# A change to a kernel

A Trainium2 kernel in raw Bass for eight cores. Each change is traced through the code before it is run; then its result is given, and at the end why.

## The inputs

The reference program's inputs, by name, type and shape, before any split over the cores:

~~~text
dense_ctx: float32 [512, 16]
ids: int32 [512, 64]
tbl_0: float32 [12500, 16]
tbl_1: float32 [1000, 16]
tbl_2: float32 [1000, 16]
tbl_3: float32 [125000, 16]
tbl_4: float32 [12500, 16]
tbl_5: float32 [1250, 16]
tbl_6: float32 [12500, 16]
tbl_7: float32 [125000, 16]
tbl_8: float32 [1000, 16]
tbl_9: float32 [1250, 16]
tbl_10: float32 [125000, 16]
tbl_11: float32 [12500, 16]
tbl_12: float32 [1250, 16]
tbl_13: float32 [125000, 16]
tbl_14: float32 [1250, 16]
tbl_15: float32 [1000, 16]
tbl_16: float32 [1250, 16]
tbl_17: float32 [1250, 16]
tbl_18: float32 [12500, 16]
tbl_19: float32 [1000, 16]
tbl_20: float32 [12500, 16]
tbl_21: float32 [12500, 16]
tbl_22: float32 [12500, 16]
tbl_23: float32 [125000, 16]
tbl_24: float32 [1250, 16]
tbl_25: float32 [12500, 16]
tbl_26: float32 [125000, 16]
tbl_27: float32 [1000, 16]
tbl_28: float32 [1250, 16]
tbl_29: float32 [1000, 16]
tbl_30: float32 [125000, 16]
tbl_31: float32 [1250, 16]
tbl_32: float32 [125000, 16]
tbl_33: float32 [12500, 16]
tbl_34: float32 [125000, 16]
tbl_35: float32 [1000, 16]
tbl_36: float32 [1250, 16]
tbl_37: float32 [1000, 16]
tbl_38: float32 [12500, 16]
tbl_39: float32 [12500, 16]
tbl_40: float32 [1250, 16]
tbl_41: float32 [125000, 16]
tbl_42: float32 [125000, 16]
tbl_43: float32 [12500, 16]
tbl_44: float32 [1250, 16]
tbl_45: float32 [1000, 16]
tbl_46: float32 [12500, 16]
tbl_47: float32 [125000, 16]
tbl_48: float32 [12500, 16]
tbl_49: float32 [1000, 16]
tbl_50: float32 [125000, 16]
tbl_51: float32 [12500, 16]
tbl_52: float32 [12500, 16]
tbl_53: float32 [1000, 16]
tbl_54: float32 [12500, 16]
tbl_55: float32 [1250, 16]
tbl_56: float32 [1000, 16]
tbl_57: float32 [1000, 16]
tbl_58: float32 [1000, 16]
tbl_59: float32 [1250, 16]
tbl_60: float32 [12500, 16]
tbl_61: float32 [1250, 16]
tbl_62: float32 [1250, 16]
tbl_63: float32 [1000, 16]
W_top1: float32 [400, 512]
b_top1: float32 [512]
W_top2: float32 [512, 256]
b_top2: float32 [256]
W_top3: float32 [256, 1]
L0_rec_W0: float32 [4096, 128]
L0_rec_W1: float32 [8192, 128]
L0_rec_W2: float32 [8192, 128]
~~~

## The kernel

This version passes the check below.

~~~python
from contextlib import ExitStack
import numpy as np
import concourse.bass as bass
from concourse import mybir
ALU = mybir.AluOpType
ACT = mybir.ActivationFunctionType
AX = mybir.AxisListType
F32 = mybir.dt.float32
F32R = mybir.dt.float32r
I32 = mybir.dt.int32
CORES = 8
P = 128
B = 512
S = B // CORES
F = 64
D = 16
N = 128
TS = P // D
TILES = S // TS
H1, H2 = 512, 256
BLOCK = 32
GROUPS = [[0], [1], [2, 3], [4, 5], [6, 7]]
NG = len(GROUPS)
GROUP_OF = {t: g for g, tiles in enumerate(GROUPS) for t in tiles}
WIDE = max(len(tiles) for tiles in GROUPS) * P
WIDTH = [len(tiles) * P for tiles in GROUPS]
LOOKUPS = [len(tiles) * TS // 2 for tiles in GROUPS]
LOOKUP0 = [sum(LOOKUPS[:g]) for g in range(NG)]
TURN = 4
NT0 = BLOCK // 2 + 1
WARMUP = 7
TURN_LEAD = 2
TURNED = [1, 2, 3, 4, 8, 12, 16]
ZBUFS = 9
ZHBUFS = 4
SPLIT = [
    [],
    [],
    [16],
    [9, 10, 11, 12, 13, 14, 15, 16],
    [0, 2, 3, 6, 7, 8, 9, 10, 11, 12, 13, 14, 15, 16],
]
POOL_PRODUCTS = [[] for _ in GROUPS]
SPLITS = [(g, n) for g in range(NG) for n in SPLIT[g]]
SPLIT_INDEX = {gn: e for e, gn in enumerate(SPLITS)}
Z_INDEX = {}
for g in range(NG):
    for n in range(NT0):
        Z_INDEX[g, n] = sum((n in POOL_PRODUCTS[g]) == (m in POOL_PRODUCTS[h]) for h, m in Z_INDEX)
POOL_Z = [sum(len(POOL_PRODUCTS[h]) for h in range(g)) for g in range(NG + 1)]
DVE_Z = [g * NT0 - POOL_Z[g] for g in range(NG + 1)]
QUAD = 4
QUADS = F // QUAD
SLOTS = TILES * QUADS
YBANKS = 5
TMPS = 4
ROLES = [
    "DDFPPDPVPDPPDVPD",
    "FPDPPVPDPDPVPDPD",
    "FDPDPVPDPDPDPDPD",
    "FDPDPVPDPDPDPDPD",
    "FDPDPVPDPDPDPDPD",
    "FDPDPVPDPDPDPDPD",
    "FDPDPDPDPDPDPDDD",
    "FPPDPDPDPDVDVVDD",
]
ROLE = "".join(ROLES)
FIRST_D = [t * QUADS + ROLES[t].index("D") for t in range(TILES)]
ADD_LAG = 3
CHUNKS = 8
CH = F // CHUNKS
AHEAD = 3
WHOLE_QUADS = 11
EARLY = -1
HIGH_AT = [-1, -1, -1, -1, -1, 0, 7, 9]
LOW_AT = [-1, -1, 0, 3, 1, 6, 9, 11]
HIGH_ORDER = sorted(range(CHUNKS), key=lambda c: HIGH_AT[c])
LOW_ORDER = sorted(range(CHUNKS), key=lambda c: LOW_AT[c])
HIGH0_AFTER = 3
BASE1_AT = 0
PRODUCTS0_AFTER = 7
W0_SUM1_AFTER = 6
def spread(g, head, tail):
    first, last = GROUPS[g - 1][0] * QUADS + head, (GROUPS[g - 1][-1] + 1) * QUADS - tail
    return [first + j * (last - first) // (STEPS - 1) for j in range(STEPS)]
LO_LAG, L0_LAG = 2, 5
STEPS = NT0 + L0_LAG
HEAD = [None, 5, 1, 5, 0]
TAIL = [None, 5, 5, 5, 5]
STEP_SLOT = [None] + [spread(g, HEAD[g], TAIL[g]) for g in range(1, NG)]
POOL_LEAD = 2
POOL_PRODUCTS_AT = {}
for g in range(1, NG):
    for n in POOL_PRODUCTS[g]:
        POOL_PRODUCTS_AT.setdefault(STEP_SLOT[g][n] - POOL_LEAD, []).append((g, n))
W0_HI_SLOT, W0_LO_SLOT = 22, 25
HALVES = 5
HALVES_SLOT = [None] + [GROUPS[g][0] * QUADS - HALVES for g in range(1, NG)]
XT_AT = [None, 4, 1, 5, 0]
XT_SLOT = [None] + [GROUPS[g - 1][0] * QUADS + XT_AT[g] for g in range(1, NG)]
FOLD_SLOTS = [7, 8, 9, 10]
H1_SLOT = 11
G_SLOT = 13
BD_SLOT = 12
SH = S // 2
LIN1_BEFORE = 1
H1_BEFORE = 0
L2_FROM = 126
L2_STEP = 5
COLS = P // SH
LOOKUP_FROM = {2: 0, 3: 12, 4: 30}
LOOKUP_SLOT = {}
for g in LOOKUP_FROM:
    for k in range(LOOKUPS[g]):
        LOOKUP_SLOT.setdefault(LOOKUP_FROM[g] + k, []).append((g, k))
EARLY_LOOKUPS = [(g, k) for g in range(NG) if g not in LOOKUP_FROM for k in range(LOOKUPS[g])]
def acc_ops():
    ops = [(k, 0, k) for k in range(SLOTS) if ROLE[k] == "D"]
    ops += [(v_slot(k), 1, k) for k in range(SLOTS) if ROLE[k] == "V"]
    return [k for _, _, k in sorted(ops)]
def v_slot(k):
    return min(k + ADD_LAG, (k // QUADS + 1) * QUADS - 1)
ACC_INDEX = {k: e for e, k in enumerate(acc_ops())}
ACT_QUADS = [k for k in range(SLOTS) if ROLE[k] != "D"]
ACT_INDEX = {k: e for e, k in enumerate(ACT_QUADS)}
SECOND = [t * QUADS + ROLES[t].index("P") for t in range(TILES)]
POOL_QUADS = [k for k in range(SLOTS) if ROLE[k] == "P" and k not in SECOND]
CHAIN = {k: sum(m // QUADS == k // QUADS and m < k for m in POOL_QUADS) % 2 for k in POOL_QUADS}
CHAIN_INDEX = {k: sum(m < k and CHAIN[m] == CHAIN[k] for m in POOL_QUADS) for k in POOL_QUADS}
TMP_QUADS = [k for k in range(SLOTS) if ROLE[k] in "PV" and k not in SECOND]
TMP_INDEX = {k: e for e, k in enumerate(TMP_QUADS)}
CHUNKS_AT = {}
for c in range(CHUNKS):
    CHUNKS_AT.setdefault(min(k for k in range(WHOLE_QUADS, 2 * QUADS) if k % QUADS * QUAD // CH == c), []).append(c)
L2_FIELDS = {s: range(min(F, (s - L2_FROM) * L2_STEP), min(F, (s - L2_FROM + 1) * L2_STEP)) for s in range(L2_FROM, SLOTS)}
L2_LATE = range(min(F, max(0, SLOTS - L2_FROM) * L2_STEP), F)
W2_SLOT, W2_STEP = 34, 3
def accs_by(t):
    return sum(k < t * QUADS for k in ACC_INDEX)
def adds_by(t, chain):
    return sum(k < t * QUADS and CHAIN[k] == chain for k in POOL_QUADS)
def acts_by(t):
    return sum(k < t * QUADS for k in ACT_QUADS)
def tower(nc, tables, ids, mask, mask2, eye, eye2, eye4, w0a, w0b, w1, w2, dense, wt1, wt1d, bt1, wt2, bt2, wt3, y):
    with ExitStack() as ctx:
        def sb(name, shape, dt=F32):
            return ctx.enter_context(nc.sbuf_tensor(name, shape, dt))
        def psum(name, shape):
            return ctx.enter_context(nc.psum_tensor(name, shape, F32))
        def sem(name):
            return ctx.enter_context(nc.semaphore(name))
        ids_sb = sb("ids_sb", [P, S // 2 + 1], I32)
        idx = sb("idx", [P, S // 2], I32)
        raw = sb("raw", [P, S // 2, D])
        ident = sb("ident", [P, P])
        ident2 = sb("ident2", [P, S])
        ident4 = sb("ident4", [P, SH])
        ones = sb("ones", [1, S])
        mask_sb = sb("mask_sb", [P, TS])
        half_mask = sb("half_mask", [P, TS // 2])
        xa = sb("xa", [P, 2, WIDE])
        xb = sb("xb", [P, 2, WIDE])
        xa_turned = sb("xa_turned", [P, TURN - 1, WIDE])
        xb_turned = sb("xb_turned", [P, TURN, WIDE])
        w0 = sb("w0", [P, NT0, N])
        w0_hi = sb("w0_hi", [P, NT0, N], F32R)
        w0_lo = sb("w0_lo", [P, NT0, N], F32R)
        w1_hi = sb("w1_hi", [P, F * N], F32R)
        w1_lo = sb("w1_lo", [P, F * N], F32R)
        w2_sb = sb("w2_sb", [P, F, N])
        gbuf = sb("gbuf", [P, F, S])
        z = sb("z", [P, ZBUFS, WIDE])
        z_hi = sb("z_hi", [P, ZHBUFS, WIDE], F32R)
        z_lo = sb("z_lo", [P, ZHBUFS, WIDE], F32R)
        h0_hi = sb("h0_hi", [P, 2, WIDE], F32R)
        h0_lo = sb("h0_lo", [P, 2, WIDE], F32R)
        xs = sb("xs", [P, TILES, F])
        xs_hi = sb("xs_hi", [P, TILES, F], F32R)
        xs_lo = sb("xs_lo", [P, TILES, F], F32R)
        bd_hi = sb("bd_hi", [P, 2, TS // 2, F], F32R)
        bd_lo = sb("bd_lo", [P, 2, TS // 2, F], F32R)
        acc_d = sb("acc_d", [P, 2, QUAD * N])
        acc_p = sb("acc_p", [P, 2, 2, QUAD * N])
        tmp = sb("tmp", [P, TMPS, QUAD * N])
        h1 = sb("h1", [P, 2, N])
        h1_hi = sb("h1_hi", [P, 2, N], F32R)
        h1_lo = sb("h1_lo", [P, 2, N], F32R)
        h0sum = sb("h0sum", [P, S])
        h1sum = sb("h1sum", [P, S])
        h0_whole = sb("h0_whole", [P, P])
        h2sum = sb("h2sum", [P, S])
        dense_t = sb("dense_t", [D, S])
        bt1_sb = sb("bt1_sb", [P, H1 // P])
        y_half = sb("y_half", [P, 1])
        y_sb = sb("y_sb", [1, S])
        yq = psum("yq", [P, YBANKS, QUAD * N])
        l0bank = psum("l0bank", [P, 512])
        gx = psum("gx", [P, 512])
        small = psum("small", [P, 512])
        ids_in = sem("ids_in")
        idx_ready = sem("idx_ready")
        lookups_issued = sem("lookups_issued")
        warmup_ready = sem("warmup_ready")
        ones_ready = sem("ones_ready")
        looked_up = [sem(f"looked_up{g}") for g in range(NG)]
        consts_in = sem("consts_in")
        w0_in = [sem("w0_in0"), sem("w0_in1")]
        w0_sum0, w0_sum1 = sem("w0_sum0"), sem("w0_sum1")
        w0_hi_ready = sem("w0_hi_ready")
        w0_lo_ready = sem("w0_lo_ready")
        w1_in = [sem(f"w1_in{c}") for c in range(CHUNKS)]
        w1_hi_ready = sem("w1_hi_ready")
        w1_lo_ready = sem("w1_lo_ready")
        w2_in = sem("w2_in")
        top_in = sem("top_in")
        base_act = sem("base_act")
        base1_act = sem("base1_act")
        base_dve = sem("base_dve")
        base_in = [None, None] + [sem(f"base_in{g}") for g in range(2, NG)]
        turned = sem("turned")
        z_ready = sem("z_ready")
        z_pool = sem("z_pool")
        z_used = sem("z_used")
        z_hi_ready = sem("z_hi_ready")
        z_lo_ready = sem("z_lo_ready")
        h0_whole_ready = sem("h0_whole_ready")
        h0_hi_ready = sem("h0_hi_ready")
        h0_lo_ready = sem("h0_lo_ready")
        h0_summed = sem("h0_summed")
        xt_ready = sem("xt_ready")
        xs_ready = sem("xs_ready")
        xs_hi_ready = sem("xs_hi_ready")
        xs_lo_ready = sem("xs_lo_ready")
        h1_hi_ready = sem("h1_hi_ready")
        h1_lo_ready = sem("h1_lo_ready")
        y_ready = sem("y_ready")
        act_quad = sem("act_quad")
        acc_half = sem("acc_half")
        pool_add = [sem("pool_add0"), sem("pool_add1")]
        fold = sem("fold")
        bd_ready = sem("bd_ready")
        g_ready = sem("g_ready")
        g_taken = sem("g_taken")
        l2_ready = sem("l2_ready")
        h2part_ready = sem("h2part_ready")
        h2turned = sem("h2turned")
        h2sum_ready = sem("h2sum_ready")
        lin1 = sem("lin1")
        hid1_act = sem("hid1_act")
        hid1_dve = sem("hid1_dve")
        lin2 = sem("lin2")
        y_half_ready = sem("y_half_ready")
        lin3 = sem("lin3")
        y_in_sbuf = sem("y_in_sbuf")
        y_out = sem("y_out")
        stage = [w2_sb[:, c * CH:(c + 1) * CH, :] for c in range(CHUNKS)]
        w0b_sb = gbuf[:].rearrange("p i s -> p (i s)")[:, 0:(NT0 - 2) * N].rearrange("p (t n) -> p t n", n=N)
        w0_flat, z_flat = w0[:].rearrange("p t n -> p (t n)"), z[:].rearrange("p b c -> p (b c)")
        wt1_sb = w0_flat[:, 0:3 * H1].rearrange("p (k f) -> p k f", f=H1)
        wt1d_sb = w0_flat[0:D, 3 * H1:4 * H1]
        wt2_sb, wt3_sb, hid1, hid2, h2part = (
            z_flat[:, a:b].rearrange("p (k f) -> p k f", f=f) for a, b, f in
            ((0, 1024, H2), (1024, 1152, P), (1152, 1408, S), (1408, 1536, P), (1536, 1792, N)))
        wt3_sb, hid2 = wt3_sb[:, 0, :], hid2[:, 0, :]
        bt2_sb = z_flat[0:1, 1792:1792 + H2]
        W0_PARTS = [(1, 6), (6, NT0 - 1)]
        l0acc, xt = l0bank[:, 0:WIDE], l0bank[:, WIDE:]
        g_halves = [gx[:, 0:TS // 2 * F], small[:, 512 - TS // 2 * F:]]
        l2_out = [l0bank[:, 0:N], gx[:, 0:N]]
        h2_out, lin2_out, y_out_bank = yq[:, YBANKS - 1, 0:S], small[:, 0:P], gx[0:1, 0:S]
        top_loads = [(wt1_sb, wt1), (wt1d_sb, wt1d), (wt2_sb, wt2), (bt1_sb[:], bt1), (bt2_sb, bt2),
                     (wt3_sb[0:S, :], wt3[0:1, :].to_broadcast([S, P])), (wt3_sb[S:P, :], wt3[1:2, :].to_broadcast([S, P])),
                     (dense_t[:], dense), (ident2[:], eye2), (ident4[:], eye4)]
        TOP_LOADED = 16 * len(top_loads)
        block = ctx.enter_context(nc.Block())
        def raw_cols(g, rows):
            k = LOOKUP0[g]
            return raw[rows, k:k + LOOKUPS[g], :].rearrange("p k d -> p (k d)")
        def base_pieces(g):
            half, buf = WIDTH[g] // 2, g % 2
            pieces = []
            for h in range(2):
                cols, r0 = slice(h * half, (h + 1) * half), h * F
                pieces += [(xa[0:F, buf, cols], raw_cols(g, slice(r0, r0 + F))),
                           (xb[0:F, buf, cols], raw_cols(g, slice(r0, r0 + F))),
                           (xa[F:P, buf, cols], raw_cols(g, slice(r0, r0 + F))),
                           (xb[F:F + BLOCK, buf, cols], raw_cols(g, slice(r0 + BLOCK, r0 + F))),
                           (xb[F + BLOCK:P, buf, cols], raw_cols(g, slice(r0, r0 + BLOCK)))]
            return pieces
        def wait_product(engine, g, n):
            if n in POOL_PRODUCTS[g]:
                engine.wait_ge(z_pool, Z_INDEX[g, n] + 1)
            else:
                engine.wait_ge(z_ready, Z_INDEX[g, n] + 1)
        def make_product(engine, nc_engine, g, n, done):
            a, b = (0, TURN) if n == NT0 - 1 else (n // TURN, n % TURN)
            cols, zi = slice(0, WIDTH[g]), g * NT0 + n
            if n > 0 or g > 0:
                engine.wait_ge(turned, g * len(TURNED) + sum(m <= n for m in TURNED))
            if zi >= ZBUFS:
                engine.wait_ge(z_used, zi - ZBUFS + 1)
            in_a = xa_turned[:, a - 1, cols] if a else xa[:, g % 2, cols]
            in_b = xb_turned[:, b - 1, cols] if b else xb[:, g % 2, cols]
            nc_engine.tensor_tensor(z[:, zi % ZBUFS, cols], in_a, in_b, ALU.mult).then_inc(done, 1)
        def wait_base(engine, g):
            if g == 0:
                engine.wait_ge(base_act, 5)
                engine.wait_ge(base_dve, 5)
            elif g == 1:
                engine.wait_ge(base1_act, 10)
            else:
                engine.wait_ge(base_in[g], 16 * 10)
        def every_other_pair(ap, odd):
            return ap.rearrange("p (a b m) n -> p a b (m n)", b=2, m=2)[:, :, odd, :]
        def quads(sl):
            return sl.rearrange("p (m n) -> p m n", n=N)
        @block.sync
        def _(sp):
            sp.dma_start(ids_sb[:], ids).then_inc(ids_in, 16)
            for part, (a, b) in enumerate(W0_PARTS):
                first, last = (0 if part == 0 else a), (b if part == 0 else NT0)
                sp.dma_start(w0[:, first:last, :], w0a[:, first:last, :]).then_inc(w0_in[part], 16)
                sp.dma_start(w0b_sb[:, a - 1:b - 1, :], w0b[:, a - 1:b - 1, :]).then_inc(w0_in[part], 16)
            sp.dma_start(ident[:], eye).then_inc(consts_in, 16)
            sp.dma_start(mask_sb[:], mask).then_inc(consts_in, 16)
            sp.dma_start(half_mask[:], mask2).then_inc(consts_in, 16)
            sp.wait_ge(lookups_issued, 1)
            for c in range(CHUNKS):
                if c >= AHEAD:
                    sp.wait_ge(w1_in[c - AHEAD], 16)
                sp.dma_start(stage[c], w1[:, c * CH:(c + 1) * CH, :]).then_inc(w1_in[c], 16)
            def bring_base(g):
                sp.wait_ge(looked_up[g], 16 * LOOKUPS[g])
                sp.wait_ge(z_ready, DVE_Z[g - 1])
                if POOL_Z[g - 1] > 0:
                    sp.wait_ge(z_pool, POOL_Z[g - 1])
                sp.wait_ge(xt_ready, g - 1)
                for out, in_ in base_pieces(g):
                    sp.dma_start(out, in_).then_inc(base_in[g], 16)
            bring_base(2)
            sp.wait_ge(y_ready, WHOLE_QUADS)
            sp.wait_ge(w1_hi_ready, CHUNKS)
            sp.wait_ge(w1_lo_ready, len(LOW_ORDER))
            bring_base(3)
            for e, c in enumerate(range(0, F, CH)):
                sp.wait_ge(y_ready, W2_SLOT + e * W2_STEP)
                for odd in range(2):
                    sp.dma_start(every_other_pair(w2_sb[:, c:c + CH, :], odd), every_other_pair(w2[:, c:c + CH, :], odd)).then_inc(w2_in, 16)
            bring_base(4)
            sp.wait_ge(z_used, NG * NT0)
            for out, in_ in top_loads:
                sp.dma_start(out, in_).then_inc(top_in, 16)
            sp.wait_ge(y_in_sbuf, 1)
            sp.dma_start(y, y_sb[:]).then_inc(y_out, 16)
            sp.wait_ge(y_out, 16)
        @block.gpsimd
        def _(pool):
            def lookup(g, k):
                col = LOOKUP0[g] + k
                nc.gpsimd.indirect_dma_start(out=raw[:, col, :], out_offset=None, in_=tables,
                                             in_offset=bass.IndirectOffsetOnAxis(ap=idx[:, col:col + 1], axis=0)
                                             ).then_inc(looked_up[g], 16)
            def block_diagonal(t):
                g = GROUP_OF[t]
                pool.wait_ge(xs_ready, g + 1)
                pool.wait_ge(xs_hi_ready, g + 1)
                if t == GROUPS[g][0]:
                    tiles = slice(t, t + len(GROUPS[g]))
                    nc.gpsimd.tensor_tensor(xs_lo[:, tiles, :], xs[:, tiles, :], xs_hi[:, tiles, :].bitcast(F32),
                                            ALU.subtract).then_inc(xs_lo_ready, 1)
                if t >= 2:
                    pool.wait_ge(g_ready, t - 1)
                pool.wait_ge(xs_lo_ready, g + 1)
                for out, in_ in ((bd_hi, xs_hi), (bd_lo, xs_lo)):
                    nc.gpsimd.tensor_tensor(out[:, t % 2], in_[:, t:t + 1, :].bitcast(F32).to_broadcast([P, TS // 2, F]),
                                            half_mask[:].unsqueeze(2).to_broadcast([P, TS // 2, F]), ALU.mult).then_inc(bd_ready, 1)
            def add(k):
                t = k // QUADS
                chain = CHAIN[k]
                pool.wait_ge(act_quad, ACT_INDEX[k] + 1)
                if CHAIN_INDEX[k] > 0:
                    pool.wait_ge(pool_add[chain], 16 * CHAIN_INDEX[k])
                nc.gpsimd.dma_start(acc_p[:, t % 2, chain, :], tmp[:, TMP_INDEX[k] % TMPS, :], accum_op=ALU.add
                                    ).then_inc(pool_add[chain], 16)
            def w0_sum_second():
                a, b = W0_PARTS[1]
                pool.wait_ge(w0_in[1], 32)
                nc.gpsimd.tensor_tensor(w0[:, a:b, :], w0[:, a:b, :], w0b_sb[:, a - 1:b - 1, :], ALU.add).then_inc(w0_sum1, 1)
            pool.wait_ge(ids_in, 16)
            nc.gpsimd.tensor_tensor(idx[:], ids_sb[:, 0:S // 2], ids_sb[:, S // 2:].to_broadcast([P, S // 2]), ALU.add).then_inc(idx_ready, 1)
            pool.wait_ge(idx_ready, 1)
            for n, (g, k) in enumerate(EARLY_LOOKUPS):
                if n == LOOKUPS[0]:
                    nc.gpsimd.memset(y_sb[:], 0.0).then_inc(lookups_issued, 1)
                if n == W0_SUM1_AFTER:
                    w0_sum_second()
                if n == PRODUCTS0_AFTER:
                    for m in POOL_PRODUCTS[0]:
                        if m == POOL_PRODUCTS[0][0]:
                            wait_base(pool, 0)
                        make_product(pool, nc.gpsimd, 0, m, z_pool)
                lookup(g, k)
            pool.wait_ge(consts_in, 16 * 3)
            for s in range(SLOTS):
                if s % QUADS == BD_SLOT:
                    block_diagonal(s // QUADS)
                for g, n in POOL_PRODUCTS_AT.get(s, ()):
                    if n == POOL_PRODUCTS[g][0]:
                        wait_base(pool, g)
                    make_product(pool, nc.gpsimd, g, n, z_pool)
                for g, k in LOOKUP_SLOT.get(s, ()):
                    lookup(g, k)
                if s in CHAIN:
                    add(s)
            for g in range(NG):
                pool.wait_ge(looked_up[g], 16 * LOOKUPS[g])
        @block.scalar
        def _(act):
            def copy(out, in_, done):
                nc.scalar.activation(out, in_, ACT.Copy).then_inc(done, 1)
            def w1_high(c):
                act.wait_ge(w1_in[c], 16)
                copy(w1_hi[:, c * CH * N:(c + 1) * CH * N], stage[c].rearrange("p i n -> p (i n)"), w1_hi_ready)
            def high(g):
                act.wait_ge(z_used, (g + 1) * NT0)
                if g >= 2:
                    act.wait_ge(y_ready, (GROUPS[g - 2][-1] + 1) * QUADS)
                copy(h0_hi[:, g % 2, 0:WIDTH[g]], l0acc[:, 0:WIDTH[g]], h0_hi_ready)
            def x_out(g):
                act.wait_ge(xt_ready, g + 1)
                n = len(GROUPS[g])
                tiles, x = slice(GROUPS[g][0], GROUPS[g][0] + n), xt[:, 0:n * F].rearrange("p (t i) -> p t i", i=F)
                copy(xs[:, tiles, :], x, xs_ready)
                act.wait_ge(xs_ready, g + 1)
                copy(xs_hi[:, tiles, :], xs[:, tiles, :], xs_hi_ready)
            def z_high(g, n):
                i = SPLIT_INDEX[g, n]
                wait_product(act, g, n)
                if i >= ZHBUFS:
                    act.wait_ge(z_used, SPLITS[i - ZHBUFS][0] * NT0 + SPLITS[i - ZHBUFS][1] + 1)
                copy(z_hi[:, i % ZHBUFS, 0:WIDTH[g]], z[:, (g * NT0 + n) % ZBUFS, 0:WIDTH[g]], z_hi_ready)
            def scale(k):
                t, q = k // QUADS, k % QUADS
                if ROLE[k] == "F" or k == SECOND[t]:
                    act.wait_ge(xs_ready, GROUP_OF[t] + 1)
                    if t >= 2:
                        act.wait_ge(fold, 4 * (t - 2) + 2)
                    out = acc_p[:, t % 2, 0 if ROLE[k] == "F" else 1, :]
                else:
                    m = TMP_INDEX[k]
                    if m >= TMPS:
                        before = TMP_QUADS[m - TMPS]
                        if ROLE[before] == "P":
                            act.wait_ge(pool_add[CHAIN[before]], 16 * (CHAIN_INDEX[before] + 1))
                        else:
                            act.wait_ge(acc_half, 2 * ACC_INDEX[before] + 2)
                    out = tmp[:, m % TMPS, :]
                act.wait_ge(y_ready, k + 1)
                for m in range(QUAD):
                    i = q * QUAD + m
                    ins = nc.scalar.activation(out[:, m * N:(m + 1) * N], yq[:, k % YBANKS, m * N:(m + 1) * N], ACT.Copy,
                                               scale=xs[:, t, i:i + 1])
                ins.then_inc(act_quad, 1)
            def g_out(t):
                act.wait_ge(g_ready, t + 1)
                for half in range(2):
                    s0 = t * TS + half * TS // 2
                    copy(gbuf[:, :, s0:s0 + TS // 2].rearrange("p i s -> p s i"), g_halves[half].rearrange("p (s i) -> p s i", i=F),
                         g_taken)
            def h1_high(t):
                act.wait_ge(fold, 4 * t + 4)
                if t >= 2:
                    act.wait_ge(g_ready, t - 1)
                copy(h1_hi[:, t % 2, :], h1[:, t % 2, :], h1_hi_ready)
            act.wait_ge(looked_up[0], 16 * LOOKUPS[0])
            for out, in_ in base_pieces(0)[1::2]:
                copy(out, in_, base_act)
            x_out(0)
            for e, c in enumerate(HIGH_ORDER):
                if e == HIGH0_AFTER:
                    act.wait_ge(z_used, NT0)
                    copy(h0_whole[:], l0acc[:, 0:P], h0_whole_ready)
                    high(0)
                if HIGH_AT[c] == EARLY:
                    w1_high(c)
            for s in range(SLOTS):
                t, q = s // QUADS, s % QUADS
                for c in HIGH_ORDER:
                    if HIGH_AT[c] == s:
                        w1_high(c)
                if s == BASE1_AT:
                    act.wait_ge(looked_up[1], 16 * LOOKUPS[1])
                    for out, in_ in base_pieces(1):
                        copy(out, in_, base1_act)
                if s == W0_HI_SLOT:
                    act.wait_ge(w0_sum0, 1)
                    act.wait_ge(w0_sum1, 1)
                    copy(w0_hi[:], w0[:], w0_hi_ready)
                if ROLE[s] != "D":
                    scale(s)
                if t >= 1 and q == H1_SLOT:
                    h1_high(t - 1)
                if t >= 1 and q == G_SLOT + 1:
                    g_out(t - 1)
                for g in range(1, NG):
                    if s == XT_SLOT[g]:
                        x_out(g)
                    for j in range(STEPS):
                        if s == STEP_SLOT[g][j] and j in SPLIT[g]:
                            z_high(g, j)
                    if s == HALVES_SLOT[g]:
                        high(g)
            h1_high(TILES - 1)
            act.wait_ge(l2_ready, 1)
            copy(h2part[:, 0, :], l2_out[0], h2part_ready)
            act.wait_ge(g_ready, TILES)
            copy(h1sum[:], small[:, 0:S], h2sum_ready)
            g_out(TILES - 1)
            act.wait_ge(l2_ready, 2)
            copy(h2part[:, 1, :], l2_out[1], h2part_ready)
            act.wait_ge(top_in, TOP_LOADED)
            for m in range(0, H1 // P, 2):
                act.wait_ge(lin1, m + 1)
                nc.scalar.activation(hid1[:, m, :], yq[:, m, 0:S], ACT.Relu, bias=bt1_sb[:, m:m + 1]).then_inc(hid1_act, 1)
        @block.vector
        def _(dve):
            def w0_sum_first():
                a, b = W0_PARTS[0]
                dve.wait_ge(w0_in[0], 32)
                nc.vector.tensor_tensor(w0[:, a:b, :], w0[:, a:b, :], w0b_sb[:, a - 1:b - 1, :], ALU.add).then_inc(w0_sum0, 1)
            def w1_low(c):
                cols = slice(c * CH * N, (c + 1) * CH * N)
                dve.wait_ge(w1_hi_ready, HIGH_ORDER.index(c) + 1)
                nc.vector.tensor_tensor(w1_lo[:, cols], stage[c].rearrange("p i n -> p (i n)"), w1_hi[:, cols].bitcast(F32),
                                        ALU.subtract).then_inc(w1_lo_ready, 1)
            def turn(g, n):
                cols = slice(0, WIDTH[g])
                if n < TURN:
                    out, in_, by = xb_turned[:, n - 1, cols], xb[:, g % 2, cols], n
                elif n == NT0 - 1:
                    out, in_, by = xb_turned[:, TURN - 1, cols], xb[:, g % 2, cols], n
                else:
                    out, in_, by = xa_turned[:, n // TURN - 1, cols], xa[:, g % 2, cols], -n
                nc.vector.stream_shuffle(out, in_, [(u + by) % BLOCK for u in range(BLOCK)]).then_inc(turned, 1)
            def product(g, n):
                if n == 0:
                    wait_base(dve, g)
                    if g >= 1 and POOL_Z[g] > 0:
                        dve.wait_ge(z_pool, POOL_Z[g])
                    for first in range(1, TURN_LEAD):
                        turn(g, first)
                if n not in POOL_PRODUCTS[g]:
                    make_product(dve, nc.vector, g, n, z_ready)
                if n + TURN_LEAD in TURNED:
                    turn(g, n + TURN_LEAD)
            def z_low(g, n):
                i, cols = SPLIT_INDEX[g, n], slice(0, WIDTH[g])
                dve.wait_ge(z_hi_ready, i + 1)
                nc.vector.tensor_tensor(z_lo[:, i % ZHBUFS, cols], z[:, (g * NT0 + n) % ZBUFS, cols],
                                        z_hi[:, i % ZHBUFS, cols].bitcast(F32), ALU.subtract).then_inc(z_lo_ready, 1)
            def low(g):
                cols = slice(0, WIDTH[g])
                dve.wait_ge(h0_hi_ready, g + 1)
                nc.vector.tensor_tensor(h0_lo[:, g % 2, cols], l0acc[:, cols], h0_hi[:, g % 2, cols].bitcast(F32),
                                        ALU.subtract).then_inc(h0_lo_ready, 1)
                first = GROUPS[g][0] * TS
                nc.vector.tensor_reduce(h0sum[:, first:first + WIDTH[g] // D], l0acc[:, cols].rearrange("p (s d) -> p s d", d=D),
                                        AX.X, ALU.add).then_inc(h0_summed, 1)
            def h1_low(t):
                dve.wait_ge(h1_hi_ready, t + 1)
                nc.vector.tensor_tensor(h1_lo[:, t % 2, :], h1[:, t % 2, :], h1_hi[:, t % 2, :].bitcast(F32),
                                        ALU.subtract).then_inc(h1_lo_ready, 1)
            def accumulate(k):
                t, q = k // QUADS, k % QUADS
                e, acc = ACC_INDEX[k], acc_d[:, t % 2, :]
                dve.wait_ge(y_ready, k + 1)
                if k == FIRST_D[t]:
                    dve.wait_ge(xs_ready, GROUP_OF[t] + 1)
                    if t >= 2:
                        dve.wait_ge(fold, 4 * (t - 1))
                    nc.vector.tensor_tensor(quads(acc), quads(yq[:, k % YBANKS, :]),
                                            xs[:, t, q * QUAD:(q + 1) * QUAD].unsqueeze(2).to_broadcast([P, QUAD, N]),
                                            ALU.mult).then_inc(acc_half, 2)
                    return
                for m in range(QUAD):
                    i, cols = q * QUAD + m, slice(m * N, (m + 1) * N)
                    if m % 2 == 0:
                        dve.wait_ge(acc_half, 2 * e - 1 + m // 2)
                    ins = nc.vector.scalar_tensor_tensor(out=acc[:, cols], in0=yq[:, k % YBANKS, cols], scalar=xs[:, t, i:i + 1],
                                                         in1=acc[:, cols], op0=ALU.mult, op1=ALU.add)
                    if m % 2 == 1:
                        ins.then_inc(acc_half, 1)
            def add(k):
                e, acc = ACC_INDEX[k], acc_d[:, (k // QUADS) % 2, :]
                dve.wait_ge(act_quad, ACT_INDEX[k] + 1)
                dve.wait_ge(acc_half, 2 * e)
                nc.vector.tensor_tensor(acc, acc, tmp[:, TMP_INDEX[k] % TMPS, :], ALU.add).then_inc(acc_half, 2)
            def fold_step(t, step):
                acc = acc_d[:, t % 2, :]
                if step < 2:
                    if step == 0:
                        dve.wait_ge(acc_half, 2 * accs_by(t + 1))
                        dve.wait_ge(act_quad, acts_by(t + 1))
                    else:
                        dve.wait_ge(fold, 4 * t + 1)
                    dve.wait_ge(pool_add[step], 16 * adds_by(t + 1, step))
                    nc.vector.tensor_tensor(acc, acc, acc_p[:, t % 2, step, :], ALU.add).then_inc(fold, 1)
                elif step == 2:
                    dve.wait_ge(fold, 4 * t + 2)
                    nc.vector.tensor_tensor(acc[:, 0:2 * N], acc[:, 0:2 * N], acc[:, 2 * N:4 * N], ALU.add).then_inc(fold, 1)
                else:
                    dve.wait_ge(fold, 4 * t + 3)
                    if t >= 2:
                        dve.wait_ge(g_ready, t - 1)
                    nc.vector.tensor_tensor(h1[:, t % 2, :], acc[:, 0:N], acc[:, N:2 * N], ALU.add).then_inc(fold, 1)
            nc.vector.memset(acc_d[:, 0, :], 0.0).then_inc(warmup_ready, 1)
            nc.vector.memset(ones[:], 1.0).then_inc(ones_ready, 1)
            w0_sum_first()
            dve.wait_ge(looked_up[0], 16 * LOOKUPS[0])
            for out, in_ in base_pieces(0)[0::2]:
                nc.vector.tensor_copy(out, in_).then_inc(base_dve, 1)
            for n in range(NT0):
                product(0, n)
            for c in LOW_ORDER:
                if LOW_AT[c] == EARLY:
                    w1_low(c)
            low(0)
            for s in range(SLOTS):
                t, q = s // QUADS, s % QUADS
                for c in LOW_ORDER:
                    if LOW_AT[c] == s:
                        w1_low(c)
                if s == W0_LO_SLOT:
                    dve.wait_ge(w0_hi_ready, 1)
                    nc.vector.tensor_tensor(w0_lo[:], w0[:], w0_hi[:].bitcast(F32), ALU.subtract).then_inc(w0_lo_ready, 1)
                if ROLE[s] == "D":
                    accumulate(s)
                for k in range(t * QUADS, s + 1):
                    if ROLE[k] == "V" and v_slot(k) == s:
                        add(k)
                if t >= 1 and q in FOLD_SLOTS:
                    fold_step(t - 1, FOLD_SLOTS.index(q))
                if t >= 1 and q == H1_SLOT + 1:
                    h1_low(t - 1)
                for g in range(1, NG):
                    for j in range(STEPS):
                        if s == STEP_SLOT[g][j] and j < NT0:
                            product(g, j)
                        if s == STEP_SLOT[g][j] and j - LO_LAG in SPLIT[g]:
                            z_low(g, j - LO_LAG)
                    if s == HALVES_SLOT[g]:
                        low(g)
            for step in range(4):
                fold_step(TILES - 1, step)
            h1_low(TILES - 1)
            dve.wait_ge(h2turned, 1)
            nc.vector.tensor_copy(h2sum[:], h2_out).then_inc(h2sum_ready, 1)
            dve.wait_ge(top_in, TOP_LOADED)
            for m in range(1, H1 // P, 2):
                dve.wait_ge(lin1, m + 1)
                nc.vector.tensor_scalar(hid1[:, m, :], yq[:, m, 0:S], bt1_sb[:, m:m + 1], 0.0, ALU.add, ALU.max).then_inc(hid1_dve, 1)
            dve.wait_ge(lin2, 1)
            nc.vector.scalar_tensor_tensor(out=hid2, in0=lin2_out, scalar=0.0, in1=wt3_sb, op0=ALU.max, op1=ALU.mult,
                                           accum_out=y_half[:]).then_inc(y_half_ready, 1)
            dve.wait_ge(lin3, 1)
            nc.vector.tensor_copy(y_sb[:], y_out_bank).then_inc(y_in_sbuf, 1)
        @block.tensor
        def _(pe):
            def turn_x(g):
                if g == 1:
                    pe.wait_ge(base1_act, 10)
                elif g > 1:
                    pe.wait_ge(base_in[g], 16 * 10)
                if g > 0:
                    pe.wait_ge(h0_lo_ready, g)
                    pe.wait_ge(h0_summed, g)
                for j in range(len(GROUPS[g])):
                    ins = nc.tensor.transpose(xt[:, j * F:(j + 1) * F], xa[0:F, g % 2, j * P:(j + 1) * P], ident[0:F, 0:F])
                ins.then_inc(xt_ready, 1)
            def contract(g, n):
                zi, out = g * NT0 + n, l0acc[:, 0:WIDTH[g]]
                if n == 0:
                    pe.wait_ge(xs_ready, g + 1)
                first, last = n == 0, n == NT0 - 1
                if n in SPLIT[g]:
                    i = SPLIT_INDEX[g, n]
                    pe.wait_ge(z_lo_ready, i + 1)
                    if i == 0:
                        pe.wait_ge(w0_lo_ready, 1)
                    hi, lo = z_hi[:, i % ZHBUFS, 0:WIDTH[g]], z_lo[:, i % ZHBUFS, 0:WIDTH[g]]
                    nc.tensor.matmul(out, w0_hi[:, n, :], hi, start=first, stop=False)
                    nc.tensor.matmul(out, w0_lo[:, n, :], hi, start=False, stop=False)
                    nc.tensor.matmul(out, w0_hi[:, n, :], lo, start=False, stop=last).then_inc(z_used, 1)
                else:
                    wait_product(pe, g, n)
                    nc.tensor.matmul(out, w0[:, n, :], z[:, zi % ZBUFS, 0:WIDTH[g]], start=first, stop=last).then_inc(z_used, 1)
            def bank_free(k):
                if ROLE[k] == "D":
                    pe.wait_ge(acc_half, 2 * ACC_INDEX[k] + 2)
                else:
                    pe.wait_ge(act_quad, ACT_INDEX[k] + 1)
            def l2_free():
                pe.wait_ge(h0_summed, NG)
                pe.wait_ge(xs_ready, NG)
                pe.wait_ge(w2_in, 32 * CHUNKS)
                pe.wait_ge(g_taken, TILES)
            def quad(k):
                t, q = k // QUADS, k % QUADS
                g = GROUP_OF[t]
                if k < WHOLE_QUADS:
                    pe.wait_ge(h0_whole_ready, 1)
                    pe.wait_ge(w1_in[q * QUAD // CH], 16)
                if k == WHOLE_QUADS or q == 0 and g > 0 and t == GROUPS[g][0]:
                    pe.wait_ge(h0_lo_ready, g + 1)
                for c in CHUNKS_AT.get(k, ()):
                    pe.wait_ge(w1_lo_ready, LOW_ORDER.index(c) + 1)
                if k >= YBANKS:
                    bank_free(k - YBANKS)
                col = (t - GROUPS[g][0]) * P
                lhs, rhs = slice(col, col + P), slice(q * QUAD * N, (q + 1) * QUAD * N)
                bank = yq[:, k % YBANKS, :]
                if k < WHOLE_QUADS:
                    c, i = q * QUAD // CH, q * QUAD % CH
                    nc.tensor.matmul(bank, h0_whole[:], stage[c][:, i:i + QUAD, :].rearrange("p i n -> p (i n)"),
                                     start=True, stop=True).then_inc(y_ready, 1)
                    return
                nc.tensor.matmul(bank, h0_hi[:, g % 2, lhs], w1_hi[:, rhs], start=True, stop=False)
                nc.tensor.matmul(bank, h0_hi[:, g % 2, lhs], w1_lo[:, rhs], start=False, stop=False)
                nc.tensor.matmul(bank, h0_lo[:, g % 2, lhs], w1_hi[:, rhs], start=False, stop=True).then_inc(y_ready, 1)
            def layer2(half, i):
                rows = slice(i % COLS * SH, (i % COLS + 1) * SH)
                ins = nc.tensor.matmul(l2_out[half][rows, :], gbuf[:, i, half * SH:(half + 1) * SH], w2_sb[:, i, :],
                                       start=(i < COLS), stop=(i >= F - COLS))
                if i == F - 1:
                    ins.then_inc(l2_ready, 1)
            def h2_turn(half):
                pe.wait_ge(h2part_ready, half + 1)
                ins = nc.tensor.matmul(h2_out[:, half * SH:(half + 1) * SH], h2part[:, half, :], ident4[:], start=True, stop=True)
                if half == 1:
                    ins.then_inc(h2turned, 1)
            def lin1_h1(m):
                nc.tensor.matmul(yq[:, m, 0:S], wt1_sb[:, 1, m * P:(m + 1) * P], h1sum[:], start=False, stop=False)
            def g_product(t):
                pe.wait_ge(h1_lo_ready, t + 1)
                pe.wait_ge(bd_ready, 2 * (t + 1))
                if t >= 1:
                    pe.wait_ge(g_taken, 2 * t)
                terms = ((h1_hi, bd_hi), (h1_hi, bd_lo), (h1_lo, bd_hi))
                for e, (left, right) in enumerate(terms):
                    for half in range(2):
                        rows = slice(half * P // 2, (half + 1) * P // 2)
                        nc.tensor.matmul(g_halves[half], left[rows, t % 2, :], right[rows, t % 2].rearrange("p s i -> p (s i)"),
                                         start=(e == 0), stop=(e == len(terms) - 1))
                nc.tensor.matmul(small[:, t * TS:(t + 1) * TS], h1[:, t % 2, :], mask_sb[:], start=True, stop=True).then_inc(g_ready, 1)
            pe.wait_ge(warmup_ready, 1)
            for _ in range(WARMUP):
                nc.tensor.matmul(yq[:, 0, :], acc_d[:, 0, 0:P], acc_d[:, 0, :], start=True, stop=True)
            pe.wait_ge(consts_in, 16 * 3)
            pe.wait_ge(base_act, 5)
            pe.wait_ge(base_dve, 5)
            turn_x(0)
            pe.wait_ge(w0_sum0, 1)
            for n in range(NT0):
                if n == W0_PARTS[1][0]:
                    pe.wait_ge(w0_sum1, 1)
                contract(0, n)
            for s in range(SLOTS):
                t, q = s // QUADS, s % QUADS
                quad(s)
                if t >= 1 and q == G_SLOT:
                    g_product(t - 1)
                for g in range(1, NG):
                    if s == XT_SLOT[g]:
                        turn_x(g)
                    for j in range(L0_LAG, STEPS):
                        if s == STEP_SLOT[g][j]:
                            contract(g, j - L0_LAG)
                for i in L2_FIELDS.get(s, ()):
                    if i == 0:
                        l2_free()
                    layer2(0, i)
            if len(L2_LATE) == F:
                l2_free()
            for i in L2_LATE:
                layer2(0, i)
            pe.wait_ge(top_in, TOP_LOADED)
            pe.wait_ge(h0_summed, NG)
            all_m = range(H1 // P)
            for m in all_m:
                if m == LIN1_BEFORE:
                    g_product(TILES - 1)
                bank_free(SLOTS - 1 - (SLOTS - 1 - m) % YBANKS)
                cols = slice(m * P, (m + 1) * P)
                nc.tensor.matmul(yq[:, m, 0:S], wt1_sb[:, 0, cols], h0sum[:], start=True, stop=False)
                nc.tensor.matmul(yq[:, m, 0:S], wt1d_sb[:, cols], dense_t[:], start=False, stop=False)
            pe.wait_ge(h2sum_ready, 1)
            h2_bank = YBANKS - 1
            bank_free(SLOTS - 1 - (SLOTS - 1 - h2_bank) % YBANKS)
            h2_turn(0)
            for m in range(H1_BEFORE):
                lin1_h1(m)
            pe.wait_ge(g_taken, 2 * TILES)
            for i in range(F):
                layer2(1, i)
            pe.wait_ge(ones_ready, 1)
            for half in range(H2 // P):
                nc.tensor.matmul(lin2_out[half * S:(half + 1) * S, :], ones[:], bt2_sb[:, half * P:(half + 1) * P],
                                 start=True, stop=False)
            for m in range(H1_BEFORE, H1 // P):
                lin1_h1(m)
            h2_turn(1)
            pe.wait_ge(h2sum_ready, 2)
            for m in all_m:
                nc.tensor.matmul(yq[:, m, 0:S], wt1_sb[:, 2, m * P:(m + 1) * P], h2sum[:], start=False, stop=True).then_inc(lin1, 1)
            for n in all_m:
                if n % 2 == 0:
                    pe.wait_ge(hid1_act, n // 2 + 1)
                else:
                    pe.wait_ge(hid1_dve, n // 2 + 1)
                for half in range(H2 // P):
                    ins = nc.tensor.matmul(lin2_out[half * S:(half + 1) * S, :], hid1[:, n, :], wt2_sb[:, n, half * P:(half + 1) * P],
                                           start=False, stop=(n == H1 // P - 1))
            ins.then_inc(lin2, 1)
            pe.wait_ge(y_half_ready, 1)
            nc.tensor.matmul(y_out_bank, y_half[:], ident2[:], start=True, stop=True).then_inc(lin3, 1)
def kernel(**inputs):
    import concourse.bacc as _bacc
    from concourse.bass_utils import run_bass_kernel_spmd as _run
    a = {name: np.ascontiguousarray(x) for name, x in inputs.items()}
    tables = np.concatenate([a[f"tbl_{f}"] for f in range(F)], axis=0)
    starts = np.cumsum([0] + [a[f"tbl_{f}"].shape[0] for f in range(F - 1)]).astype(np.int32)
    id_base = np.concatenate([starts, starts]).reshape(P, 1)
    part, tile = np.arange(P)[:, None], np.arange(NT0)[None, :]
    quadrant, row = part // BLOCK, part % BLOCK
    by_a = np.where(tile == NT0 - 1, 0, tile // TURN * TURN)
    by_b = np.where(tile == NT0 - 1, NT0 - 1, tile % TURN)
    first = BLOCK * np.array([0, 1, 0, 1])[quadrant] + (row - by_a) % BLOCK
    second = BLOCK * np.array([0, 1, 1, 0])[quadrant] + (row + by_b) % BLOCK
    w0 = a["L0_rec_W0"]
    def by_rows(w, rows):
        return np.ascontiguousarray(w.reshape(-1, rows, w.shape[-1]).transpose(1, 0, 2))
    mask = (np.arange(P)[:, None] // D == np.arange(TS)).astype(np.float32)
    shared = {
        "tables": tables, "mask": mask, "mask2": np.concatenate([mask[0:F, 0:TS // 2]] * 2, axis=0), "eye": np.eye(P, dtype=np.float32),
        "eye2": np.concatenate([np.eye(S, dtype=np.float32)] * 2, axis=0),
        "eye4": np.concatenate([np.eye(SH, dtype=np.float32)] * COLS, axis=0),
        "w0a": w0[first * F + second], "w0b": w0[(second * F + first)[:, 1:NT0 - 1]],
        "w1": by_rows(a["L0_rec_W1"], N), "w2": by_rows(a["L0_rec_W2"], N),
        "wt1": by_rows(a["W_top1"][0:3 * N], P), "wt1d": a["W_top1"][3 * N:],
        "bt1": np.ascontiguousarray(a["b_top1"].reshape(-1, P).T), "wt2": by_rows(a["W_top2"], P),
        "bt2": a["b_top2"].reshape(1, H2), "wt3": a["W_top3"].reshape(-1, P),
    }
    order = ["tables", "ids", "mask", "mask2", "eye", "eye2", "eye4", "w0a", "w0b", "w1", "w2", "dense", "wt1", "wt1d", "bt1", "wt2",
             "bt2", "wt3"]
    maps = []
    for core in range(CORES):
        rows = slice(core * S, (core + 1) * S)
        ids, lookups, s0 = a["ids"][rows], [], 0
        for tiles in GROUPS:
            half = len(tiles) * TS // 2
            lookups.append(np.concatenate([ids[s0:s0 + half].T, ids[s0 + half:s0 + 2 * half].T], axis=0))
            s0 += 2 * half
        own = {"ids": np.ascontiguousarray(np.concatenate(lookups + [id_base], axis=1)), "dense": np.ascontiguousarray(a["dense_ctx"][rows].T)}
        maps.append({f"{n}_dram": (own | shared)[n] for n in order})
    nc = _bacc.Bacc("TRN2", target_bir_lowering=False, num_devices=CORES)
    args = [nc.dram_tensor(n, x.shape, mybir.dt.from_np(x.dtype), kind="ExternalInput").ap() for n, x in maps[0].items()]
    args.append(nc.dram_tensor("y_dram", (1, S), F32, kind="ExternalOutput").ap())
    tower(nc, *args)
    r = _run(nc, maps, core_ids=list(range(CORES)))
    return np.concatenate([r.results[core]["y_dram"].reshape(S, 1) for core in range(CORES)], axis=0)
~~~

## The check

Each version is built for the chip and then run in the instruction-level simulator with its race detector on. The run must end, and the outputs must be finite and agree with the reference within bounds. A version can fail by a data race, a semaphore race, a deadlock, NaN or inf, wrong values, a read of memory that it has not written, or a refusal by the build. The simulator fills memory that was never written with NaN and refuses most reads of bytes that still belong to an earlier tile.

## Change 1, to the kernel above

~~~diff
--- before.py
+++ after.py
@@ -103,8 +103,8 @@
 G_SLOT = 13
 BD_SLOT = 12
 SH = S // 2
-LIN1_BEFORE = 1
-H1_BEFORE = 0
+LIN1_BEFORE = 2
+EARLY_FOLD = SLOTS - 2
 L2_FROM = 126
 L2_STEP = 5
 COLS = P // SH
@@ -119,7 +119,8 @@
     ops += [(v_slot(k), 1, k) for k in range(SLOTS) if ROLE[k] == "V"]
     return [k for _, _, k in sorted(ops)]
 def v_slot(k):
-    return min(k + ADD_LAG, (k // QUADS + 1) * QUADS - 1)
+    t = k // QUADS
+    return min(k + (ADD_LAG if t < TILES - 1 else 1), (t + 1) * QUADS - 1)
 ACC_INDEX = {k: e for e, k in enumerate(acc_ops())}
 ACT_QUADS = [k for k in range(SLOTS) if ROLE[k] != "D"]
 ACT_INDEX = {k: e for e, k in enumerate(ACT_QUADS)}
@@ -241,6 +242,7 @@
         bd_ready = sem("bd_ready")
         g_ready = sem("g_ready")
         g_taken = sem("g_taken")
+        g_taken_last = sem("g_taken_last")
         l2_ready = sem("l2_ready")
         h2part_ready = sem("h2part_ready")
         h2turned = sem("h2turned")
@@ -463,7 +465,7 @@
                 ins.then_inc(act_quad, 1)
             def g_out(t):
                 act.wait_ge(g_ready, t + 1)
-                for half in range(2):
+                for half in range(2 if t < TILES - 1 else 1):
                     s0 = t * TS + half * TS // 2
                     copy(gbuf[:, :, s0:s0 + TS // 2].rearrange("p i s -> p s i"), g_halves[half].rearrange("p (s i) -> p s i", i=F),
                          g_taken)
@@ -513,9 +515,8 @@
             h1_high(TILES - 1)
             act.wait_ge(l2_ready, 1)
             copy(h2part[:, 0, :], l2_out[0], h2part_ready)
-            act.wait_ge(g_ready, TILES)
+            g_out(TILES - 1)
             copy(h1sum[:], small[:, 0:S], h2sum_ready)
-            g_out(TILES - 1)
             act.wait_ge(l2_ready, 2)
             copy(h2part[:, 1, :], l2_out[1], h2part_ready)
             act.wait_ge(top_in, TOP_LOADED)
@@ -574,6 +575,8 @@
                 t, q = k // QUADS, k % QUADS
                 e, acc = ACC_INDEX[k], acc_d[:, t % 2, :]
                 dve.wait_ge(y_ready, k + 1)
+                if k == SLOTS - 1:
+                    dve.wait_ge(fold, 4 * t + 1)
                 if k == FIRST_D[t]:
                     dve.wait_ge(xs_ready, GROUP_OF[t] + 1)
                     if t >= 2:
@@ -598,11 +601,14 @@
             def fold_step(t, step):
                 acc = acc_d[:, t % 2, :]
                 if step < 2:
+                    last = t == TILES - 1
                     if step == 0:
-                        dve.wait_ge(acc_half, 2 * accs_by(t + 1))
+                        dve.wait_ge(acc_half, 2 * (accs_by(t + 1) - last))
                         dve.wait_ge(act_quad, acts_by(t + 1))
                     else:
                         dve.wait_ge(fold, 4 * t + 1)
+                        if last:
+                            dve.wait_ge(acc_half, 2 * accs_by(t + 1))
                     dve.wait_ge(pool_add[step], 16 * adds_by(t + 1, step))
                     nc.vector.tensor_tensor(acc, acc, acc_p[:, t % 2, step, :], ALU.add).then_inc(fold, 1)
                 elif step == 2:
@@ -640,6 +646,8 @@
                         add(k)
                 if t >= 1 and q in FOLD_SLOTS:
                     fold_step(t - 1, FOLD_SLOTS.index(q))
+                if s == EARLY_FOLD:
+                    fold_step(TILES - 1, 0)
                 if t >= 1 and q == H1_SLOT + 1:
                     h1_low(t - 1)
                 for g in range(1, NG):
@@ -650,9 +658,13 @@
                             z_low(g, j - LO_LAG)
                     if s == HALVES_SLOT[g]:
                         low(g)
-            for step in range(4):
+            for step in range(1, 4):
                 fold_step(TILES - 1, step)
             h1_low(TILES - 1)
+            dve.wait_ge(g_ready, TILES)
+            s0 = S - TS // 2
+            nc.vector.tensor_copy(gbuf[:, :, s0:S].rearrange("p i s -> p s i"), g_halves[1].rearrange("p (s i) -> p s i", i=F)
+                                  ).then_inc(g_taken_last, 1)
             dve.wait_ge(h2turned, 1)
             nc.vector.tensor_copy(h2sum[:], h2_out).then_inc(h2sum_ready, 1)
             dve.wait_ge(top_in, TOP_LOADED)
@@ -741,12 +753,14 @@
             def lin1_h1(m):
                 nc.tensor.matmul(yq[:, m, 0:S], wt1_sb[:, 1, m * P:(m + 1) * P], h1sum[:], start=False, stop=False)
             def g_product(t):
-                pe.wait_ge(h1_lo_ready, t + 1)
+                pe.wait_ge(h1_hi_ready, t + 1)
                 pe.wait_ge(bd_ready, 2 * (t + 1))
                 if t >= 1:
                     pe.wait_ge(g_taken, 2 * t)
                 terms = ((h1_hi, bd_hi), (h1_hi, bd_lo), (h1_lo, bd_hi))
                 for e, (left, right) in enumerate(terms):
+                    if left is h1_lo:
+                        pe.wait_ge(h1_lo_ready, t + 1)
                     for half in range(2):
                         rows = slice(half * P // 2, (half + 1) * P // 2)
                         nc.tensor.matmul(g_halves[half], left[rows, t % 2, :], right[rows, t % 2].rearrange("p s i -> p (s i)"),
@@ -783,31 +797,33 @@
                 l2_free()
             for i in L2_LATE:
                 layer2(0, i)
+            g_product(TILES - 1)
             pe.wait_ge(top_in, TOP_LOADED)
             pe.wait_ge(h0_summed, NG)
             all_m = range(H1 // P)
-            for m in all_m:
-                if m == LIN1_BEFORE:
-                    g_product(TILES - 1)
+            def lin1_first(m):
                 bank_free(SLOTS - 1 - (SLOTS - 1 - m) % YBANKS)
                 cols = slice(m * P, (m + 1) * P)
                 nc.tensor.matmul(yq[:, m, 0:S], wt1_sb[:, 0, cols], h0sum[:], start=True, stop=False)
                 nc.tensor.matmul(yq[:, m, 0:S], wt1d_sb[:, cols], dense_t[:], start=False, stop=False)
-            pe.wait_ge(h2sum_ready, 1)
-            h2_bank = YBANKS - 1
-            bank_free(SLOTS - 1 - (SLOTS - 1 - h2_bank) % YBANKS)
-            h2_turn(0)
-            for m in range(H1_BEFORE):
-                lin1_h1(m)
-            pe.wait_ge(g_taken, 2 * TILES)
+            for m in range(LIN1_BEFORE):
+                lin1_first(m)
+            pe.wait_ge(g_taken, 2 * TILES - 1)
+            pe.wait_ge(g_taken_last, 1)
             for i in range(F):
                 layer2(1, i)
+            for m in range(LIN1_BEFORE, H1 // P):
+                lin1_first(m)
             pe.wait_ge(ones_ready, 1)
             for half in range(H2 // P):
                 nc.tensor.matmul(lin2_out[half * S:(half + 1) * S, :], ones[:], bt2_sb[:, half * P:(half + 1) * P],
                                  start=True, stop=False)
-            for m in range(H1_BEFORE, H1 // P):
+            pe.wait_ge(h2sum_ready, 1)
+            for m in all_m:
                 lin1_h1(m)
+            h2_bank = YBANKS - 1
+            bank_free(SLOTS - 1 - (SLOTS - 1 - h2_bank) % YBANKS)
+            h2_turn(0)
             h2_turn(1)
             pe.wait_ge(h2sum_ready, 2)
             for m in all_m:
~~~

### Trace

1. Diff hunks in order.
   - Constants: `LIN1_BEFORE` becomes 2, `H1_BEFORE` goes, `EARLY_FOLD = SLOTS - 2` = 126.
   - `v_slot`: lag 1 in tile 7, which changes `ACC_INDEX`.
   - New semaphore `g_taken_last`.
   - `g_out`: tile 7 copies only half 0 (PSUM `gx`).
   - ACT tail: `g_out(7)` now precedes the `h1sum` copy, and the separate `g_ready` wait goes.
   - `accumulate(127)`: extra wait on `fold`.
   - `fold_step`: tile 7's step 0 waits for one acc op fewer, and step 1 takes that wait.
   - DVE loop: fold step 0 of tile 7 at slot 126, and the tail runs steps 1 to 3.
   - DVE tail: copies `g_halves[1]` (PSUM `small`) to `gbuf`.
   - `g_product`: the `h1_lo_ready` wait is moved to the third term.
   - PE tail: reordered, and the `h2sum_ready` wait comes later.

2. Does the order of `ACC_INDEX` still match DVE issue? Tile 7 is `FPPDPDPDPDVDVVDD`, slots 112 to 127. The D slots are 115, 117, 119, 121, 123, 126, 127; the V slots are 122, 124, 125, with add slots 123, 125, 126. The sort gives 115, 117, 119, 121, 123, 122, 124, 126, 125, 127. In a slot DVE issues `accumulate(s)` first, then `add(k)`, so 123 then 122, and 126 then 125. The orders agree, and 127 is last. In earlier tiles the lag stays 3.

3. Early fold. At s=126, after `accumulate(126)` and `add(125)`, step 0 waits `2 * (accs_by(t + 1) - last)`, which is every acc op but 127, then all `act_quad`, then `pool_add[0]` in full. `fold` stood at 28 after tile 6's four steps at slots 119 to 122, so it becomes 29. At 127, `dve.wait_ge(fold, 4 * t + 1)` is 29, so the accumulation into `acc` follows the fold. Step 1 waits `fold` 29 and all of `acc_half`. The read-modify-write chain on `acc_d` is closed by semaphores, as the Trainium skill's VectorE page asks for same-engine dependences.

4. Can the wait at 126 stall for ever? It needs ACT's `scale(125)`, whose `tmp` slot was last used by quad 118, a P quad, so the pool frees it. The pool's adds at 114, 116, 118 and 120 come before its `block_diagonal(7)` at 124. ACT's `h1_high(6)` at 123 needs `fold` 28, issued by DVE at 122. PE's quad 125 needs bank 120 freed, by ACT. No edge returns to DVE slot 126, so no cycle.

5. `g_product`. The first two terms read `h1_hi`, covered by `pe.wait_ge(h1_hi_ready, t + 1)`. The third waits `h1_lo_ready`. The last matmul reads `h1`, written by fold step 3, which ACT awaited (`fold` 4t+4) before making `h1_hi`; the order is inherited. For t=7 the entry wait `g_taken` is 14, which tiles 0 to 6 supply as 2 each.

6. `g_taken` counts: 14 plus 1 from tile 7 is 15, and PE waits `2 * TILES - 1` = 15 plus `g_taken_last` 1. Early `l2_free` wants 8, i.e. tiles 0 to 3, which are samples 0 to 31, what `layer2(0, i)` reads. The DVE copy writes samples 60 to 63 and ACT writes 56 to 59: disjoint, and both awaited before `layer2(1, i)`. The DVE operands hold 4 × 64 fp32 on each side, with one PSUM input and an SBUF output, which is legal.

7. Who else touches bank `small` while DVE copies its columns 256 to 511? DVE starts after `dve.wait_ge(g_ready, TILES)`. ACT, after `act.wait_ge(g_ready, t + 1)` with the same value 8, copies half 0 from `gx`, then runs `copy(h1sum[:], small[:, 0:S], h2sum_ready)`. That copy has no wait on `g_taken_last`, and the DVE copy has none on `h2sum_ready`. So a ScalarE read and a VectorE read of one bank, all quadrants, are unordered. The skill's PSUM page says that two engines on one bank and quadrant collide, reads against reads included and disjoint columns included. ACT's preceding `gx` copy of 256 columns may delay it, but nothing on the page makes that an order. In the code before the change ACT did both reads itself in sequence. This suspicion stays open as a bank conflict.

8. Next, the moved `h2sum_ready` wait. What does PE write before it? After `layer2(1, i)` and `lin1_first(2)`, `lin1_first(3)`, PE issues `nc.tensor.matmul(lin2_out[half * S:(half + 1) * S, :], ones[:], ...start=True`, where `lin2_out` is `small[:, 0:P]`. Only afterwards comes `pe.wait_ge(h2sum_ready, 1)`. The reader is ACT's `h1sum` copy from `small[:, 0:64]`, whose completion increments `h2sum_ready`.

9. Does any other wait cover that pair? PE's waits between `g_ready` 8 and the bias matmul are `top_in`, `h0_summed`, `bank_free` of old quads, `g_taken` 15, `g_taken_last` 1 and `ones_ready`. `g_taken` 15 comes from the `g_out(7)` copy, which ACT issues before the `h1sum` copy; its completion says nothing about the later one. `g_taken_last` comes from DVE. `layer2(1, i)` waits on nothing from ACT, and `lin1_first` reads no `h1sum`. So the write of columns 0 to 127 and the read of columns 0 to 63 overlap in bytes and are unordered. The 64 `layer2(1, i)` matmuls between them make a late read unlikely in time, but that is not an order. Before the change PE waited `h2sum_ready` 1 ahead of these matmuls.

10. Remaining tail. `h2sum_ready` has two incrementers, ACT then DVE, but DVE's copy waits `h2turned`, which PE raises only after passing `h2sum_ready` 1; no ambiguous wait. `lin1_h1` follows that wait, and all four `yq` banks received their `start=True` matmul before. `h2_turn(0)` waits `h2part_ready` 1 and the freeing of bank 4. DVE waits for `h2turned` only after `g_taken_last`, so PE is not blocked by it. No deadlock appears. If the reads happen early the values come out right.

11. Weighing. Two unordered pairs, both in bank `small`: ACT's `h1sum` read against DVE's half-1 read, and the same ACT read against PE's bias matmul. The first is nearer in time; the second overlaps in bytes and lacks an edge on every schedule. Both belong to the same class. The early fold and the counts close. The forecast is a data race reported at bank `small` near the end of the kernel.

Verdict before the run: it fails with a data race (chance of passing: 5 in 100).

### Result

The version failed with a data race.

~~~text
PsumBankConflict: PSUM bank conflict (core 0): Activation READ(small) and the earlier DVE READ(small) both use PSUM bank 7, partitions 0-31, and nothing orders them: the earlier instruction is DVE instruction #418 and engine Activation is only synchronized with DVE instructions through #417.
Prior Instruction I-1972 : DVE TensorCopy wait:S[g_ready]>=8 out=[dt.float32@gbuf_set+60:[[4096, 128], [1, 4], [64, 64]]] in=[dt.float32@small_set+256:[[512, 128], [1, 256]]]  update:S[g_taken_last]++1
Current Instruction I-1082 : ACT Activation out=[dt.float32@h1sum_set:[[64, 128], [1, 64]]] in=[dt.float32@small_set:[[512, 128], [1, 64]], 0, 1, 0] func=ActivationFunctionType.Copy  update:S[h2sum_ready]++1
~~~

## Trying a fix

Step 7 found this pair: I-2000-range names aside, I-1972 is the DVE copy of `small` from column 256, and I-1082 the ACT `h1sum` copy; ACT knows DVE only through #417, not #418. ACT must wait for `g_taken_last`. Step 9's PE overwrite needs its earlier wait too.

~~~diff
--- before.py
+++ after.py
@@ -517,4 +517,5 @@
             copy(h2part[:, 0, :], l2_out[0], h2part_ready)
             g_out(TILES - 1)
+            act.wait_ge(g_taken_last, 1)
             copy(h1sum[:], small[:, 0:S], h2sum_ready)
             act.wait_ge(l2_ready, 2)
@@ -815,9 +816,9 @@
             for m in range(LIN1_BEFORE, H1 // P):
                 lin1_first(m)
+            pe.wait_ge(h2sum_ready, 1)
             pe.wait_ge(ones_ready, 1)
             for half in range(H2 // P):
                 nc.tensor.matmul(lin2_out[half * S:(half + 1) * S, :], ones[:], bt2_sb[:, half * P:(half + 1) * P],
                                  start=True, stop=False)
-            pe.wait_ge(h2sum_ready, 1)
             for m in all_m:
                 lin1_h1(m)
~~~

`g_taken_last` orders DVE's read of `small` before ACT's. The moved `h2sum_ready` wait puts ACT's read before the bias matmuls and still covers `lin1_h1`. DVE's copy needs only `g_ready` 8, so no cycle forms, and its later `h2sum_ready` increment still follows `h2turned`. The counts stay the same. The remaining risk is a hidden fault in the early fold or in the split of `gbuf` between two engines. Chance of passing: 90 in 100.

The patched version passed the check.

The pass agrees with the code that the two hunks together close both unordered pairs; neither pair was tested alone, and the patched version was not run on a chip. The patch cures the fault and gives up the overlap of the two reads of `small`. DVE's copy waiting for `h2sum_ready` 1 would order them too. The cause's "I-2000-range names aside" refers to nothing: the message names I-1972 and I-1082.

## Why change 1 failed

The deciding rule is on the Trainium skill's PSUM page: two engines may not use one bank and quadrant at once, reads and disjoint columns included. Before the change ACT made both reads itself, one after the other, and PE passed `pe.wait_ge(h2sum_ready, 1)` ahead of its bias matmuls.

A chip is exposed as well: the page measured ScalarE and VectorE reads overlapping in time raising `PSUM_COLLISION`, mostly with wrong data. ACT's `gx` copy may separate them, but orders nothing.

The trace in hindsight. Step 7 decided it: it named the pair in the message and the missing wait, and the result settles what it left open as a suspicion. Steps 8 and 9's second pair, PE's bias matmul against the `h1sum` read, is not named by the message; it rests on the code, which shows no edge between them. The patched version added ACT's wait and moved PE's in one run, so its pass does not show what the second pair would have done alone. The closures on the early fold, the `g_taken` count of 15 and the absence of a deadlock fit the pass, since the patch leaves those lines alone.

To carry over. When a PSUM copy is moved from one engine to another, list every other engine's accesses to that bank in the same quadrants, reads and disjoint columns included, and find the semaphore that now replaces the old engine's own order; when a wait is moved later, check each read and write it used to precede.
